# A change to a kernel

A Trainium2 kernel in raw Bass. Each change is traced through the code before it is run; then its result is given, and at the end why.

## The inputs

From the reference program:

~~~python
kernel_name = 'mk_decoder_preln_d1_seqx_r2_1687d3'
~~~

The reference program's inputs, by name, type and shape:

~~~text
x: float32 [16, 100, 512]
ctx_768: float32 [16, 722, 384]
L0_attn_Wq: float32 [512, 512]
L0_attn_bq: float32 [512]
L0_attn_Wk: float32 [512, 512]
L0_attn_bk: float32 [512]
L0_attn_Wv: float32 [512, 512]
L0_attn_bv: float32 [512]
L0_attn_Wo: float32 [512, 512]
L0_attn_bo: float32 [512]
L0_xattn_q_w: float32 [512, 512]
L0_xattn_q_b: float32 [512]
L0_xattn_kv_w: float32 [384, 1024]
L0_xattn_kv_b: float32 [1024]
L0_xattn_proj_w: float32 [512, 512]
L0_xattn_proj_b: float32 [512]
L0_ffn_gate_w: float32 [8, 512]
L0_ffn_gate_b: float32 [8]
L0_ffn_expert_w: float32 [8, 512, 512]
L0_ffn_expert_b: float32 [8, 512]
~~~

## The kernel

This version passes the check below. Parts that the changes do not touch are left out, as marked.

~~~python
from contextlib import ExitStack
import concourse.bass as bass
import numpy as np
from concourse import mybir
F32 = mybir.dt.float32
F16 = mybir.dt.float16
ALU = mybir.AluOpType
ACT = mybir.ActivationFunctionType
AXIS = mybir.AxisListType
P = 128
B, L, D = 16, 100, 512
LC, DC = 722, 384
H, DH = 16, 32
E = 8
T = B * L
KD, KC = D // P, DC // P
HT = P // DH
CT = 6
CW = 121
LCP = CT * CW
HC = LC // 2
HP = LCP // 2
TT = (T + P - 1) // P
TLAST = T - (TT - 1) * P
WSCALE = 32.0
PSCALE = 1.0 / (WSCALE * WSCALE)
SOFT = PSCALE / float(np.sqrt(DH))
EPS = 1e-5
MASKED = -1e30
BANK = 512
# ... lines 31 to 45 left out
    ["X2T", "CV1", "CQ"],
    ["CV2", "CV3"],
    ["CV4"],
    ["CV5"],
# ... lines 50 to 64 stand in the diff
        return len(names), sum(c in SPLIT for c in names)
    def _before(self, which):
        every = [c for step in STEP_CHUNKS for c in step]
# ... lines 68 to 75 stand in the diff
        head = every - 2
        if isinstance(self.n, int):
            start = self._before(0)
        else:
            start = 2 * head + (0 if self.odd else every)
        return (start + self.order.index(chunk)) % 2
    def done(self, chunk):
        return self._before(0) + self.order.index(chunk) + 1
    def high_done(self, chunk):
        return self._before(1) + sum(c in SPLIT for c in self.order[:self.order.index(chunk) + 1])
    def all_before(self):
        return self._before(0)
def build_layer(nc, x, ctx, sWq, sbq, sWk, sbk, sWv, sbv, sWo, sbo, cWq, cbq, cWkv, cbkv, cWp, cbp,
                gW, gb, eW, eb, rope, x2_dram, out):
    with ExitStack() as stack:
        def sb(name, shape, dt=F32):
            return stack.enter_context(nc.sbuf_tensor(name, shape, dt))
        def sem(name):
            return stack.enter_context(nc.semaphore(name))
# ... lines 95 to 98 left out
        ident = sb("ident", [P, P])
# ... lines 100 to 105 left out
        half = sb("half", [P, 1])
# ... lines 107 to 119 left out
        c_raw = sb("c_raw", [CW, CT, DC])
        c_flat = c_raw[:].rearrange("p t c -> p (t c)")
        s_sc = c_flat[0:L, 0:H * L].rearrange("q (g c) -> q g c", g=4)
        s_scT = s_sc.bitcast(F16)
        s_max, s_sum, s_rinv = sb("s_max", [L, H]), sb("s_sum", [L, H]), sb("s_rinv", [L, H])
# ... lines 125 to 131 stand in the diff
        c_rinv = sb("c_rinv", [L, H])
        c_out = sb("c_out", [L, D])
        arena = sb("arena", [P, 2, H, LC], F16)
        stack_k = [arena[0:3 * DH, i] for i in range(2)]
        flat32 = arena[:].rearrange("p a h c -> p (a h c)").bitcast(F32)
        psum = stack.enter_context(nc.psum_tensor("psum", [P, 8, BANK], F32))
# ... lines 138 to 140 left out
        const_loaded, setup_done, ident_done = sem("const_loaded"), sem("setup_done"), sem("ident_done")
        bias_ready_T, bias_done = sem("bias_ready_T"), sem("bias_done")
        raw_loaded = [sem(f"raw_loaded{i}") for i in range(5)]
        raw2_loaded = sem("raw2_loaded")
        wT_ready, wT_high, wT_low = sem("wT_ready"), sem("wT_high"), sem("wT_low")
        w_high, w_low = sem("w_high"), sem("w_low")
        x_loaded, ctx_loaded = sem("x_loaded"), sem("ctx_loaded")
        chunk_ready, chunk_high, chunk_out = sem("chunk_ready"), sem("chunk_high"), sem("chunk_out")
        bn_done, stats_done, ln_shift, ln_rstd, norm_done = (
            sem(n) for n in ("bn_done", "stats_done", "ln_shift", "ln_rstd", "norm_done"))
        x_biased = sem("x_biased")
        qk_rotated, qk_high, qk_split = (sem(n) for n in ("qk_rotated", "qk_high", "qk_split"))
        cq_high, cq_split = sem("cq_high"), sem("cq_split")
        s_max_done, s_shifted, s_exp, s_sum_done, s_rinv_done, s_out_done = (
            sem(n) for n in ("s_max_done", "s_shifted", "s_exp", "s_sum_done", "s_rinv_done", "s_out_done"))
        cq_stacked = [sem(f"cq_stacked{c}") for c in range(HT)]
        k_stacked = [sem(f"k_stacked{c}") for c in range(HT)]
        score_ready, max_done, bias_ready, exp_done = (
            sem(n) for n in ("score_ready", "max_done", "bias_ready", "exp_done"))
        pT_ready, pT_high, pT_low, pT_out, head_done = (
            sem(n) for n in ("pT_ready", "pT_high", "pT_low", "pT_out", "head_done"))
        c_rinv_done, c_summed, c_out_done = sem("c_rinv_done"), sem("c_summed"), sem("c_out_done")
        bv_high, bv_split, bv_ready, bv_folded = (sem(n) for n in ("bv_high", "bv_split", "bv_ready", "bv_folded"))
        x2_stored = sem("x2_stored")
        wait_over = sem("wait_over")
        def wait_alone(engine, semaphore, value):
            engine.wait_ge(semaphore, value)
            if not isinstance(value, int):
                engine.sem_inc(wait_over, 1)
        def split3(pe, out_ap, pairs):
            last = None
            for i, (a, b) in enumerate(pairs):
                for j, (pa, pb) in enumerate(((0, 0), (0, 1), (1, 0))):
# ... lines 174 to 183 stand in the diff
        wT_e = [w_cross["q"], w_cross["p"]]
# ... lines 185 to 191 stand in the diff
        best = sb("best", [P, TT])
        g_now = sb("g_now", [P, 2, TT])
        gT_tok = c_flat[0:E, 0:TT * P].rearrange("e (t p) -> e t p", t=TT)
        e_bias = c_flat[0:E, TT * P:TT * P + D]
        y_zeroed, g_loaded = sem("y_zeroed"), sem("g_loaded")
# ... lines 197 to 212 stand in the diff
                body(2 * i + 1, 1, i, True)
                body(2 * i + 2, 0, i + 1, True)
            for e in range(E - 3, E):
# ... lines 216 to 236 stand in the diff
                n = min(P, T - t * P)
                sp.wait_ge(y_done, TT * (E - 1) + t + 1)
# ... lines 239 to 245 stand in the diff
                pe.wait_ge(e_low, c - 1)
            for o in range(KD):
# ... lines 248 to 352 stand in the diff
            def step(op):
                op.then_inc(route, 1)
                done[0] += 1
# ... lines 356 to 369 stand in the diff
            step(dve.tensor_tensor(gates, gates, over(best), ALU.mult))
            dve.wait_ge(rank_set, E)
            for i in range(2):
                src = gates if i == 0 else tie
                step(dve.tensor_reduce(best[:], src, AXIS.X, ALU.max))
# ... lines 375 to 377 left out
                if i == 0:
                    step(dve.tensor_tensor(picked, first, over(best), ALU.is_equal))
                    step(dve.scalar_tensor_tensor(tie, picked, -4.0, gates, ALU.mult, ALU.add))
                else:
                    step(dve.tensor_tensor(first, first, over(best), ALU.is_equal))
                    step(dve.tensor_tensor(picked, picked, first, ALU.add))
            step(dve.tensor_tensor(gates, gates, picked, ALU.mult))
# ... lines 385 to 411 stand in the diff
            body(Iteration(0, False, tail=False))
            with engine.Fori(0, (peel_from - 1) // 2) as i:
                body(Iteration(2 * i + 1, True))
                body(Iteration(2 * i + 2, False))
            for n in range(peel_from, B):
# ... lines 417 to 421 left out
        def load_ctx(sp, m):
            full = CT - 1
            sp.dma_start(c_raw[:, 0:full], ctx[m, 0:full * CW].rearrange("(t p) c -> p t c", p=CW))\
              .then_inc(ctx_loaded, 16)
            sp.dma_start(c_raw[0:LC - full * CW, full], ctx[m, full * CW:LC]).then_inc(ctx_loaded, 16)
        def sync_iteration(sp, it):
            n, m = it.n, it.n + 1
# ... lines 429 to 434 stand in the diff
            if it.prep:
                odd_m = not it.odd
                if not (isinstance(n, int) and n == B - 2):
                    wait_alone(sp, chunk_out, it.done("OP"))
# ... lines 439 to 441 left out
                wait_alone(sp, chunk_out, it.done(f"CK{2 * KD - 1}"))
                for c in range(HT):
                    for r, part in enumerate((0, 0, 1)):
                        sp.dma_start(stack_k[odd_m][DH * r:DH * (r + 1), c::HT],
                                     split_k[DH * c:DH * (c + 1), part]).then_inc(k_stacked[c], 16)
                wait_alone(sp, cq_split, m + 1)
                for c in range(HT):
# ... lines 449 to 454 stand in the diff
            for i, b in enumerate((sbq, sbk, cbq, cbkv[0:D], sbv, cbkv[D:2 * D])):
                sp.dma_start(b_rows[KD * i:KD * (i + 1)], b.rearrange("(m p) -> m p", p=P)).then_inc(const_loaded, 16)
            for dst, b in ((b_so, sbo), (b_cp, cbp)):
                sp.dma_start(dst[:], b.partition_broadcast(L)).then_inc(const_loaded, 16)
            sp.dma_start(g_bias[:], gb.partition_broadcast(P)).then_inc(const_loaded, 16)
# ... lines 460 to 476 left out
        def pe_chunk(pe, it, name):
# ... lines 478 to 480 left out
            done = it.done(name)
            if not (isinstance(done, int) and done <= 2):
                pe.wait_ge(chunk_out, done - 2)
            last = None
            kind, i = name[:2], int(name[2:]) if name[2:].isdigit() else 0
            if name in ("X1T", "X2T"):
                pe.wait_ge(norm_done, 2 * m + (1 if name == "X1T" else 2))
                for k in range(KD):
                    last = pe.transpose(f[:, k * L:(k + 1) * L], x_norm[:, k * P:(k + 1) * P], ident[0:L, 0:L])
            elif name in ("SQ", "SK", "CQ"):
                pe.wait_ge(chunk_out, it.done("X2T" if name == "CQ" else "X1T"))
                w = w_cross["q"] if name == "CQ" else w_self[name[1].lower()]
                for o in range(KD):
                    last = split3(pe, f[:, o * L:(o + 1) * L],
                                  [(lambda p, k=k: w[:, k, p, o * P:(o + 1) * P], lambda p, k=k: xT[:, p, k])
                                   for k in range(KD)])
            elif name == "SV":
                last = split3(pe, f[0:L, 0:D], [(lambda p, k=k: xT[:, p, k], lambda p, k=k: w_self["v"][:, k, p])
                                                for k in range(KD)])
            elif kind == "SS":
                pe.wait_ge(qk_split, 2 * m + 2)
                rows = slice(DH * i, DH * (i + 1))
                for o in range(KD):
                    for c, (a, b) in enumerate(((QHIGH, KHIGH), (QHIGH, KLOW), (QLOW, KHIGH))):
                        last = pe.matmul(f[0:L, o * L:(o + 1) * L], split_qk[rows, a, o], split_qk[rows, b, o],
                                         start=c == 0, stop=c == 2)
            elif kind == "SP":
                pe.wait_ge(s_exp, 2 * m + i // 2 + 1)
                for j in range(4):
                    last = pe.transpose(f[0:L, j * L:(j + 1) * L], s_sc[:, i, j * L:(j + 1) * L], ident[0:L, 0:L])
            elif kind == "SO":
                pe.wait_ge(chunk_out, it.done("SP3"))
                for j in range(H // 2):
                    h = H // 2 * i + j
                    for p in range(2):
                        c = (p * 4 + h // 4) * L
                        last = pe.matmul(f[0:L, j * 2 * DH:(j + 1) * 2 * DH], s_scT[:, h % 4, c:c + L],
                                         sv[:, h].rearrange("k p d -> k (p d)"), start=p == 0, stop=p == 1)
            elif name in ("OT", "TT"):
# ... lines 520 to 524 left out
                for k in range(KD):
                    last = pe.transpose(f[:, k * L:(k + 1) * L], src[:, k * P:(k + 1) * P], ident[0:L, 0:L])
            elif name in ("OP", "TP"):
                pe.wait_ge(chunk_out, it.done("OT" if name == "OP" else "TT"))
                w = w_self["o"] if name == "OP" else w_cross["p"]
                last = split3(pe, f[0:L, 0:D], [(lambda p, k=k: oT[:, p, k], lambda p, k=k: w[:, k, p])
                                                for k in range(KD)])
            elif kind == "CX":
                pe.wait_ge(ctx_loaded, 16 * 2 * (m + 1))
                k, hf = i // 2, i % 2
                for j in range(3):
                    last = pe.transpose(f[:, j * CW:(j + 1) * CW], c_raw[:, 3 * hf + j, k * P:(k + 1) * P],
                                        ident[0:CW, 0:CW])
            elif kind == "CK":
                pe.wait_ge(chunk_out, it.done("CX5"))
                o, hf = i // 2, i % 2
# ... lines 541 to 546 stand in the diff
                              [(lambda p, k=k: cT[:, k, p, i * CW:(i + 1) * CW],
                                lambda p, k=k: w_kv[:, k, p, D:2 * D]) for k in range(KC)])
            last.then_inc(chunk_ready, 1)
        def pe_scores(pe, n, odd, h):
# ... lines 551 to 553 left out
            if h < HT:
                pe.wait_ge(k_stacked[h], 16 * 3 * (n + 1))
                pe.wait_ge(cq_stacked[h], 16 * 3 * (n + 1))
            for hf in range(2):
                last = pe.matmul(score[h % 2][0:L, hf, 0:HC], stack_q[odd][:, h],
                                 stack_k[odd][:, h, hf * HC:(hf + 1) * HC], start=True, stop=True)
            last.then_inc(score_ready, 1)
        def pe_head_out(pe, n, odd, h):
            pe.wait_ge(pT_out, H * n + h + 1)
            o = OCOL + 2 * DH * (h % 2)
            for t in range(CT):
                for p in range(2):
                    last = pe.matmul(pT[0:L, h % 4 // 2, o:o + 2 * DH], probT[:, p, t * L:(t + 1) * L],
                                     cv[odd][:, t, h].rearrange("k p d -> k (p d)"),
                                     start=t + p == 0, stop=t + p == CT)
            last.then_inc(head_done, 1)
        def pe_transpose_probs(pe, n, h):
# ... lines 571 to 574 left out
            for t in range(CT):
                last = pe.transpose(pT[0:CW, t // 3, (t % 3) * L:(t % 3 + 1) * L],
                                    prob[h % 2][:, t * CW:(t + 1) * CW], ident[0:L, 0:L])
            last.then_inc(pT_ready, 1)
# ... lines 579 to 600 left out
        def _(pe):
            pe.wait_ge(ident_done, 2)
            pe.wait_ge(const_loaded, 16 * 10)
            pe.transpose(psum[:, 7, 0:6 * KD], b_rows[:], ident[0:6 * KD, 0:6 * KD]).then_inc(bias_ready_T, 1)
            raw = flat32[:, 0:5 * KD * D].rearrange("p (w k f) -> p w k f", w=5, k=KD)
            for i in range(4 * KD):
# ... lines 607 to 612 left out
                for o in range(KD):
                    last = pe.transpose(psum[:, i % 8, o * P:(o + 1) * P], raw[:, w, o, k * P:(k + 1) * P], ident[:])
                last.then_inc(wT_ready, 1)
# ... lines 616 to 626 left out
        def act_chunk(act, it, name):
# ... lines 628 to 630 left out
            act.wait_ge(chunk_ready, it.done(name))
            kind, i = name[:2], int(name[2:]) if name[2:].isdigit() else 0
# ... lines 633 to 641 left out
            elif kind == "CX":
                op = act.activation(cT[:, i // 2, 0, (i % 2) * HP:(i % 2 + 1) * HP], f[:, 0:HP], ACT.Copy)
            elif kind == "CK":
                if i == 0 and not (isinstance(it.n, int) and it.n < 0):
                    for c in range(HT):
# ... lines 647 to 652 stand in the diff
        def act_exp(act, n, odd, h):
            act.wait_ge(bias_ready, H * n + h + 1)
            act.activation(prob[h % 2][:, 0:LC].rearrange("q (a k) -> q a k", a=2), score[h % 2][0:L, :, 0:HC],
                           ACT.Exp, bias=c_bias[:, int(odd), h:h + 1], scale=SOFT,
# ... lines 657 to 682 left out
        def _(act):
# ... lines 684 to 689 left out
            act.activation(w_cross["q"][:, :, 0], raw[:, 4], ACT.Copy, scale=WSCALE).then_inc(w_high, 1)
            act.wait_ge(raw2_loaded, 16 * 2)
            act.activation(w_cross["p"][:, :, 0], raw[:, 0], ACT.Copy, scale=WSCALE).then_inc(w_high, 1)
            kv = flat32[:, KD * D:KD * D + KC * 2 * D].rearrange("p (k f) -> p k f", k=KC)
            act.activation(w_kv[:, :, 0], kv, ACT.Copy, scale=WSCALE).then_inc(w_high, 1)
# ... lines 695 to 697 left out
        def dve_chunk(dve, it, name):
# ... lines 699 to 701 left out
            kind, i = name[:2], int(name[2:]) if name[2:].isdigit() else 0
            if name in SPLIT:
                dve.wait_ge(chunk_high, it.high_done(name))
            else:
                dve.wait_ge(chunk_ready, it.done(name))
            def low(dst, src, high):
                return dve.tensor_tensor(dst, src, high, ALU.subtract)
# ... lines 709 to 733 left out
            elif name == "OP":
                dve.wait_ge(x_biased, 2 * m + 1)
                if not (isinstance(n, int) and n < 1):
                    dve.wait_ge(x2_stored, 16 * n)
                op = dve.scalar_tensor_tensor(x_mid[odd_m][:], f[0:L, 0:D], PSCALE, x_in[:], ALU.mult, ALU.add)
            elif name == "TP":
                buf = x_mid[not it.odd]
                dve.wait_ge(x_biased, 2 * n)
                op = dve.scalar_tensor_tensor(buf[:], f[0:L, 0:D], PSCALE, buf[:], ALU.mult, ALU.add)
            elif kind == "CX":
                c = slice((i % 2) * HP, (i % 2 + 1) * HP)
                op = low(cT[:, i // 2, 1, c], f[:, 0:HP], cT[:, i // 2, 0, c])
            elif kind == "CK":
# ... lines 747 to 752 stand in the diff
        def dve_max(dve, n, odd, h):
            g = H * n + h
            dve.wait_ge(score_ready, g + 1)
            if not (isinstance(g, int) and g < 2 * H):
# ... lines 757 to 771 left out
        def dve_heads_sum(dve, n, group):
            dve.wait_ge(head_done, H * n + 4 * group + 4)
            parts = pT[0:L, :, OCOL:OCOL + 4 * DH].rearrange("q a (b p d) -> q a b p d", p=2, d=DH)
            return dve.tensor_reduce(
                c_out[:, 4 * DH * group:4 * DH * (group + 1)].rearrange("q (a b d) -> q a b d", a=2, b=2),
                parts.rearrange("q a b p d -> q a b d p"), AXIS.X, ALU.add)
        def dve_stats(dve, src, count):
            if not (isinstance(count, int) and count < 1):
                dve.wait_ge(ln_shift, 2 * count)
# ... lines 781 to 790 stand in the diff
                    dve.tensor_reduce(s_sum[:, 8 * i:8 * i + 8],
                                      s_sc[:, 2 * i:2 * i + 2].rearrange("q g (j k) -> q (g j) k", j=4),
                                      AXIS.X, ALU.add).then_inc(s_sum_done, 1)
                    if i == 1:
                        dve.wait_ge(s_sum_done, 2 * m + 2)
                        dve.reciprocal(s_rinv[:].rearrange("q (o g) -> q g o", g=HT),
                                       s_sum[:].rearrange("q (g o) -> q g o", g=HT)).then_inc(s_rinv_done, 1)
# ... lines 798 to 823 left out
        def dve_prep(dve, it, name):
            dve_chunk(dve, it, name)
            if name[:2] == "SS":
                i = int(name[2])
                dve.wait_ge(chunk_out, it.done(name))
                dve.tensor_reduce(s_max[:, 4 * i:4 * i + 4], s_sc[:, i].rearrange("q (j k) -> q j k", j=4),
                                  AXIS.X, ALU.max).then_inc(s_max_done, 1)
            if name == "OP":
                dve.wait_ge(chunk_out, it.done("OP"))
                dve_stats(dve, x_mid[not it.odd][:], 2 * (it.n + 1) + 1)
        @block.vector
        def _(dve):
            raw = flat32[:, 0:5 * KD * D].rearrange("p (w k f) -> p w k f", w=5, k=KD)
            dve.memset(ident[:], 0.0).then_inc(ident_done, 1)
            dve.memset(mask[:], 0.0).then_inc(setup_done, 1)
            dve.memset(c_raw[96:CW, CT - 1], 0.0).then_inc(setup_done, 1)
            for i in range(2):
                last = dve.memset(prob[i][:, LC:LCP], 0.0)
            last.then_inc(setup_done, 1)
            dve.memset(half[:], -0.5).then_inc(setup_done, 1)
            for e in range(E):
                dve.memset(rank[:, e:e + 1], float(E - e)).then_inc(rank_set, 1)
# ... lines 846 to 854 left out
            for i in range(4 * KD):
                dve.wait_ge(wT_high, i + 1)
                w = w_self["qkvo"[i // KD]]
                dve.scalar_tensor_tensor(w[:, i % KD, 1], psum[:, i % 8], WSCALE, w[:, i % KD, 0],
                                         ALU.mult, ALU.subtract).then_inc(wT_low, 1)
# ... lines 860 to 871 left out
        def pool_norm(pool, src, count, x_bias):
            wait_alone(pool, stats_done, count + 1)
            pool.tensor_scalar(shift[0:L, 0:1], moments[0:L, 0:1], -1.0, None, ALU.mult).then_inc(ln_shift, 1)
            pool.tensor_scalar(shift[0:L, 1:2], moments[0:L, 1:2], EPS, None, ALU.add).then_inc(ln_shift, 1)
            pool.wait_ge(ln_shift, 2 * count + 2)
            pool.tensor_tensor(rstd[0:L], shift[0:L, 1:2], half[0:L], ALU.pow).then_inc(ln_rstd, 1)
# ... lines 878 to 881 left out
            pool.tensor_tensor(src, src, x_bias[:], ALU.add).then_inc(x_biased, 1)
# ... lines 883 to 886 left out
        def pool_iteration(pool, it):
            n, m = it.n, it.n + 1
            begun = not (isinstance(n, int) and n <= 0)
            if it.prep:
                for i, name in enumerate(("SQ", "SK")):
                    tmp = (tmp_q, tmp_k)[i]
                    pool.wait_ge(chunk_out, it.done(name))
# ... lines 894 to 901 left out
                    else:
                        pool.tensor_copy(split_qk[:, KHIGH], tmp_k[:]).then_inc(qk_high, 1)
                        pool.wait_ge(qk_high, m + 1)
                        pool.tensor_tensor(split_qk[:, KLOW], tmp_k[:], split_qk[:, KHIGH], ALU.subtract)\
                            .then_inc(qk_split, 1)
            if begun:
                pool.wait_ge(c_rinv_done, n)
                pool.wait_ge(pT_out, H * n + 1) if it.cross else pool.wait_ge(c_summed, 1)
# ... lines 910 to 915 stand in the diff
                    scores = s_sc[:, g].rearrange("q (j k) -> q j k", j=4)
                    pool.tensor_tensor(scores, scores, s_max[:, 4 * g:4 * g + 4].unsqueeze(2).to_broadcast([L, 4, L]),
                                       ALU.subtract).then_inc(s_shifted, 1)
                for i in range(2):
                    pool.wait_ge(s_rinv_done, m + 1)
                    pool.wait_ge(chunk_out, it.done(f"SO{i}"))
                    heads = s_out[:, i * D // 2:(i + 1) * D // 2].rearrange("q (h d) -> q h d", h=H // 2)
                    pool.tensor_tensor(heads, heads, s_rinv[:, i * H // 2:(i + 1) * H // 2].unsqueeze(2)
                                       .to_broadcast([L, H // 2, DH]), ALU.mult).then_inc(s_out_done, 1)
                pool_norm(pool, x_mid[not it.odd][:], 2 * m + 1, b_cp)
                wait_alone(pool, chunk_out, it.done("CQ"))
# ... lines 927 to 930 left out
        def _(pool):
            pool.wait_ge(ident_done, 1)
            pool.affine_select(out=ident[:], in_=ident[:], compare_op=ALU.not_equal, fill=1.0, base=0,
                               pattern=[[-1, P]], channel_multiplier=1).then_inc(ident_done, 1)
            pool.wait_ge(setup_done, 4)
            pool.affine_select(out=mask[:], in_=mask[:], compare_op=ALU.is_ge, fill=MASKED, base=0,
                               pattern=[[-1, L]], channel_multiplier=1).then_inc(setup_done, 1)
# ... lines 938 to 944 stand in the diff
        "L0_ffn_expert_b"]
def rotation_table():
    i = np.arange(DH // 2, dtype=np.float32)
    theta = np.arange(L, dtype=np.float32)[None, :] * np.power(np.float32(10000.0), -2.0 * i / DH,
                                                               dtype=np.float32)[:, None]
    both = (np.cos(theta) + np.sin(theta)).astype(np.float32)
# ... lines 951 to 966 left out
~~~

## The check

Each version is built for the chip and then run in the instruction-level simulator with its race detector on. The run must end, and the outputs must be finite and agree with the reference within bounds. A version can fail by a data race, a semaphore race, a deadlock, NaN or inf, wrong values, a read of memory that it has not written, or a refusal by the build. The simulator fills memory that was never written with NaN and refuses most reads of bytes that still belong to an earlier tile. The race detector takes semaphore waits and drains, with what follows from them, as order. Queue order serves between TensorE's matmuls and transposes, except in the row-tile case below; on another engine it does not order a compute instruction's write after an earlier compute instruction's read, whatever the distance. It also counts as data races, when nothing orders them, two engines on one PSUM bank and 32-partition quadrant, reads included; two matmuls from different row tiles of one tiling mode into one bank and quadrant; and two Pool instructions in which different Q7 cores both read or both write the same 16 partitions, the cores being counted from each operand's start partition. A wait on an engine's compute instruction covers its earlier compute instructions. Most reads of SBUF or PSUM bytes last written under another tensor's name are refused, padding included.

## Change 1, to the kernel above

~~~diff
--- before.py
+++ after.py
@@ -50,15 +50,23 @@
 ]
 EXP_STEPS = (5, 6)
 SUM_STEPS = (6, 7)
+EARLY = 11
+FFN_CHUNKS = {
+    B - 1: {0: ["FG0", "FW0"], 1: ["FW1"], 2: ["FW2", "FW3"], **{t + 3: [f"FX{t}"] for t in range(EARLY)}},
+    B: {0: ["FL0"], 15: [f"FX{t}" for t in range(EARLY, TT)] + ["FL1"]},
+}
 PE_ORDER = "S0OT123"
 ACT_ORDER = "0PE123"
 DVE_ORDER = "M0L123"
 SPLIT = ("X1T", "SV", "SP0", "SP1", "SP2", "SP3", "OT", "X2T", "TT") + tuple(
-    [f"CX{c}" for c in range(6)] + [f"CK{c}" for c in range(8)] + [f"CV{c}" for c in range(6)])
+    [f"CX{c}" for c in range(6)] + ["FG0"] + [f"FW{k}" for k in range(KD)] + [f"FX{t}" for t in range(TT)] + [f"CK{c}" for c in range(8)] + [f"CV{c}" for c in range(6)])
 class Iteration:
     def __init__(self, n, odd, cross=True, prep=True, tail=True):
         self.n, self.odd, self.cross, self.prep, self.tail = n, odd, cross, prep, tail
         self.steps = [[c for c in step if (tail if c in ("TT", "TP") else prep)] for step in STEP_CHUNKS]
+        if isinstance(n, int):
+            for step, chunks in FFN_CHUNKS.get(n, {}).items():
+                self.steps[step] = self.steps[step] + chunks
         self.order = [c for step in self.steps for c in step]
     @staticmethod
     def _count(names):
@@ -68,8 +76,9 @@
         head = self._count([c for c in every if c not in ("TT", "TP")])[which]
         each = self._count(every)[which]
         if isinstance(self.n, int):
+            last = ["TT", "TP"] + [c for step in FFN_CHUNKS[B - 1].values() for c in step]
             return 0 if self.n < 0 else head if self.n == 0 else (
-                2 * head + (min(self.n, B - 1) - 1) * each + (self.n - B + 1 > 0) * self._count(["TT", "TP"])[which])
+                2 * head + (min(self.n, B - 1) - 1) * each + (self.n - B + 1 > 0) * self._count(last)[which])
         return 2 * head + (self.n - 1) * each
     def bank(self, chunk):
         every = sum(len(s) for s in STEP_CHUNKS)
@@ -125,7 +134,8 @@
         oT = xT
         cT = sb("cT", [P, KC, 2, LCP], F16)
         split_k = sb("split_k", [P, 2, KD, LC], F16)
-        cv = [sb(f"cv{i}", [CW, CT, H, 2, DH], F16) for i in range(2)]
+        cv_all = [sb(f"cv{i}", [P, CT * H * 2 * DH], F16) for i in range(2)]
+        cv = [c[0:CW].rearrange("k (t h p d) -> k t h p d", t=CT, h=H, p=2) for c in cv_all]
         prob = [sb(f"prob{i}", [L, LCP]) for i in range(2)]
         probT = sb("probT", [CW, 2, CT * L], F16)
         c_max, c_bias, c_sum = (sb(n, [L, 2, H]) for n in ("c_max", "c_bias", "c_sum"))
@@ -174,10 +184,13 @@
                     last = pe.matmul(out_ap, a(pa), b(pb), start=(i == 0 and j == 0),
                                      stop=(i == len(pairs) - 1 and j == 2))
             return last
-        xT3 = arena[:].rearrange("p a h c -> p (a h c)")[:, 0:2 * KD * TT * P]\
-            .rearrange("p (s k t) -> p s k t", s=2, k=KD)
-        raw_e = [flat32[:, KD * TT * P + i * KD * D:KD * TT * P + (i + 1) * KD * D]
-                 .rearrange("p (o h) -> p o h", o=KD) for i in range(2)]
+        arena16 = arena[:].rearrange("p a h c -> p (a h c)")
+        xT3 = [(arena16[:, t * 2 * D:(t + 1) * 2 * D] if t < EARLY
+                else cv_all[0][:, 2 * KD * D + (t - EARLY) * 2 * D:2 * KD * D + (t - EARLY + 1) * 2 * D])
+               .rearrange("p (s k t) -> p s k t", s=2, k=KD) for t in range(TT)]
+        k_flat = split_k[:].rearrange("p s k c -> p (s k c)").bitcast(F32)
+        raw_e = [r.rearrange("p (o h) -> p o h", o=KD)
+                 for r in (k_flat[:, 5 * TT * E:5 * TT * E + KD * D], cv_all[0].bitcast(F32)[:, 0:KD * D])]
         self32 = w_self_all[:].rearrange("p w k s f -> p (w k s f)").bitcast(F32)
         y = self32[:, 0:TT * D].rearrange("p (t d) -> p t d", t=TT)
         y_norm = [self32[:, (TT + i) * D:(TT + i + 1) * D] for i in range(2)]
@@ -185,7 +198,6 @@
         stats3, moments3 = sb("stats3", [P, 2, 6]), sb("moments3", [P, TT, 2])
         rstd3, nmean3 = sb("rstd3", [P, TT]), sb("nmean3", [P, TT])
         g_raw, g_T, g_bias = x_in[0:E], sb("g_T", [P, 2, KD, E], F16), sb("g_bias", [P, E])
-        k_flat = split_k[:].rearrange("p s k c -> p (s k c)").bitcast(F32)
         gates, picked, first, tie, g_scaled = (
             k_flat[:, i * TT * E:(i + 1) * TT * E].rearrange("p (t e) -> p t e", e=E) for i in range(5))
         rank = sb("rank", [P, E])
@@ -197,16 +209,14 @@
         y_loaded = [sem(f"y_loaded{t}") for t in range(TT)]
         e_loaded = [sem(f"e_loaded{i}") for i in range(2)]
         f_bn, f_stats, f_half, f_rstd, f_norm = (sem(n) for n in ("f_bn", "f_stats", "f_half", "f_rstd", "f_norm"))
-        f_T, f_high, f_low = sem("f_T"), sem("f_high"), sem("f_low")
-        gT_ready, gT_high, gT_low = sem("gT_ready"), sem("gT_high"), sem("gT_low")
-        logits_ready, route, g_exp = sem("logits_ready"), sem("route"), sem("g_exp")
+        route, g_exp = sem("route"), sem("g_exp")
         tokT_ready, tokT_out, eb_ready, eb_out = (sem(n) for n in ("tokT_ready", "tokT_out", "eb_ready", "eb_out"))
         e_T, e_high, e_low = sem("e_T"), sem("e_high"), sem("e_low")
         g_now_set, y_ready, y_done, y_stored = (sem(n) for n in ("g_now_set", "y_ready", "y_done", "y_stored"))
         rank_set = sem("rank_set")
         last_it = Iteration(B, False, cross=False, prep=False)
-        ALL_CHUNKS = last_it.all_before() + 2
-        ROUTED = 21
+        ALL_CHUNKS = last_it.all_before() + len(last_it.order)
+        ROUTED = 20
         def experts(engine, body):
             body(0, 0, 0, True)
             with engine.Fori(0, (E - 4) // 2) as i:
@@ -216,21 +226,19 @@
                 body(e, e % 2, e // 2, e < E - 1)
         def load_expert(sp, e, odd):
             sp.dma_start(raw_e[odd], eW[e].rearrange("(o p) h -> p o h", p=P)).then_inc(e_loaded[odd], 16)
+        def load_y(sp, t):
+            n = min(P, T - t * P)
+            sp.wait_ge(x2_stored, 16 * ((t * P + n - 1) // L + 1))
+            if t == TT - 1:
+                sp.wait_ge(y_zeroed, 1)
+            sp.dma_start(y[0:n, t], x2_dram.rearrange("b l d -> (b l) d")[t * P:t * P + n]).then_inc(y_loaded[t], 16)
         def ffn_sync(sp):
             sp.wait_ge(chunk_out, ALL_CHUNKS)
-            sp.wait_ge(x2_stored, 16 * B)
-            sp.wait_ge(y_zeroed, 1)
-            sp.dma_start(g_raw, gW).then_inc(g_loaded, 16)
-            sp.dma_start(e_bias, eb).then_inc(g_loaded, 16)
-            for t in range(TT):
-                n = min(P, T - t * P)
-                sp.dma_start(y[0:n, t], x2_dram.rearrange("b l d -> (b l) d")[t * P:t * P + n]).then_inc(y_loaded[t], 16)
-                if t == 3:
-                    load_expert(sp, 0, 0)
-            load_expert(sp, 1, 1)
             def next_raw(e, odd, pair, more):
-                if not isinstance(e, int) or e < E - 2:
-                    wait_alone(sp, e_low, KD * (e + 1))
+                if isinstance(e, int) and e == 0:
+                    load_expert(sp, 2, 0)
+                elif not isinstance(e, int) or e < E - 2:
+                    wait_alone(sp, e_low, KD * e)
                     load_expert(sp, e + 2, odd)
             experts(sp, next_raw)
             for t in range(TT):
@@ -239,7 +247,7 @@
                 sp.dma_start(out.rearrange("b l d -> (b l) d")[t * P:t * P + n], y[0:n, t]).then_inc(y_stored, 16)
             sp.wait_ge(y_stored, 16 * TT)
         def pe_expert_T(pe, e, odd, pair, k):
-            c = KD * e + k
+            c = KD * (e - 1) + k
             if k == 0:
                 pe.wait_ge(e_loaded[odd], 16 * (pair + 1))
             if not (isinstance(c, int) and c < 2):
@@ -248,105 +256,70 @@
                 last = pe.transpose(psum[:, 4 + k % 2, o * P:(o + 1) * P], raw_e[odd][:, o, k * P:(k + 1) * P], ident[:])
             last.then_inc(e_T, 1)
         def ffn_tensor(pe):
-            pe.wait_ge(chunk_out, ALL_CHUNKS)
-            pe.wait_ge(g_loaded, 32)
-            for k in range(KD):
-                last = pe.transpose(psum[:, 7, k * E:(k + 1) * E], g_raw[:, k * P:(k + 1) * P], ident[0:E, 0:E])
-            last.then_inc(gT_ready, 1)
-            pe.wait_ge(gT_low, 1)
-            for t in range(TT):
-                pe.wait_ge(f_norm, t + 1)
-                if t >= 4:
-                    pe.wait_ge(f_low, t - 3)
-                for k in range(KD):
-                    last = pe.transpose(psum[:, t % 4, k * P:(k + 1) * P], y_norm[t % 2][:, k * P:(k + 1) * P], ident[:])
-                last.then_inc(f_T, 1)
-                if t >= 1:
-                    pe_logits(pe, t - 1)
-            pe_logits(pe, TT - 1).then_inc(logits_ready, 1)
-            for k in range(KD):
-                pe_expert_T(pe, 0, 0, 0, k)
-            pe.wait_ge(route, ROUTED)
-            for t in range(TT):
-                if t >= 4 and t % 4 == 0:
-                    pe.wait_ge(tokT_out, t // 4)
-                last = pe.transpose(psum[0:E, 6, (t % 4) * P:(t % 4 + 1) * P], gates[:, t], ident[:])
-                if t % 4 == 3 or t == TT - 1:
-                    last.then_inc(tokT_ready, 1)
-            for t in range(TT):
-                pe.wait_ge(tokT_out, t // 4 + 1)
+            def tile(e, odd, t):
+                c = TT * e + t
+                if not (isinstance(e, int) and c < 4):
+                    pe.wait_ge(y_done, c - 1 if t < 2 and not odd else c - 3)
+                split3(pe, psum[:, (t + odd) % 4, 0:D],
+                       [(lambda p, k=k: xT3[t][:, p, k], lambda p, k=k: wT_e[odd][:, k, p])
+                        for k in range(KD)]).then_inc(y_ready, 1)
+            def bias(t):
                 if t >= 2:
                     pe.wait_ge(eb_out, t - 1)
-                pe.matmul(psum[:, 2 + t % 2, 0:D], gT_tok[:, t], e_bias, start=True, stop=True).then_inc(eb_ready, 1)
+                pe.matmul(psum[:, 6 + t % 2, 0:D], gT_tok[:, t], e_bias, start=True, stop=True).then_inc(eb_ready, 1)
+            def expert_0():
+                for t in range(4):
+                    tile(0, 0, t)
+                    if t == 1:
+                        pe_expert_T(pe, 1, 1, 0, 0)
+                pe.wait_ge(route, ROUTED)
+                for t in range(TT):
+                    if t % 4 == 0 and t >= 8:
+                        pe.wait_ge(tokT_out, t // 4 - 1)
+                    last = pe.transpose(psum[0:E, 6 + t // 4 % 2, (t % 4) * P:(t % 4 + 1) * P], gates[:, t], ident[:])
+                    if t % 4 == 3 or t == TT - 1:
+                        last.then_inc(tokT_ready, 1)
+                for t in range(4, TT):
+                    tile(0, 0, t)
+                    if t % 3 == 1:
+                        pe_expert_T(pe, 1, 1, 0, t // 3)
+                    if t == 5:
+                        pe.wait_ge(tokT_out, (TT + 3) // 4)
+                        pe.wait_ge(g_loaded, 32)
+                    for b in bias_tiles(t):
+                        bias(b)
             def expert(e, odd, pair, more):
+                if isinstance(e, int) and e == 0:
+                    return expert_0()
                 for t in range(TT):
-                    c = TT * e + t
                     if t == 0:
-                        pe.wait_ge(e_low, KD * (e + 1))
-                    if not (isinstance(e, int) and c < 2):
-                        pe.wait_ge(y_done, c - 1)
-                    split3(pe, psum[:, (t + odd) % 4, 0:D],
-                           [(lambda p, k=k: xT3[:, p, k, t * P:(t + 1) * P], lambda p, k=k: wT_e[odd][:, k, p])
-                            for k in range(KD)]).then_inc(y_ready, 1)
+                        pe.wait_ge(e_low, KD * e)
+                    tile(e, odd, t)
                     if more and t % 3 == 1 and t // 3 < KD:
                         pe_expert_T(pe, e + 1, 1 - odd, pair + odd, t // 3)
-            pe.wait_ge(eb_out, TT)
+            pe.wait_ge(chunk_out, ALL_CHUNKS)
             experts(pe, expert)
-        def pe_logits(pe, t):
-            pe.wait_ge(f_low, t + 1)
-            return split3(pe, psum[:, 7, 64 + t * E:64 + (t + 1) * E],
-                          [(lambda p, k=k: xT3[:, p, k, t * P:(t + 1) * P], lambda p, k=k: g_T[:, p, k])
-                           for k in range(KD)])
+        def bias_tiles(t):
+            return range(2 * (t - 6), min(2 * (t - 5), TT)) if t >= 6 else ()
         def ffn_scalar(act):
-            act.wait_ge(gT_ready, 1)
-            act.activation(g_T[:, 0].rearrange("p k e -> p (k e)"), psum[:, 7, 0:KD * E], ACT.Copy, scale=WSCALE)\
-               .then_inc(gT_high, 1)
-            for t in range(TT):
-                act.wait_ge(f_T, t + 1)
-                act.activation(xT3[:, 0, :, t * P:(t + 1) * P], psum[:, t % 4].rearrange("p (k t) -> p k t", k=KD),
-                               ACT.Copy).then_inc(f_high, 1)
             def expert_high(e, odd, k):
-                act.wait_ge(e_T, KD * e + k + 1)
+                act.wait_ge(e_T, KD * (e - 1) + k + 1)
                 act.activation(wT_e[odd][:, k, 0], psum[:, 4 + k % 2], ACT.Copy, scale=WSCALE).then_inc(e_high, 1)
-            for k in range(KD):
-                expert_high(0, 0, k)
-            act.wait_ge(route, 3)
-            act.activation(gates, gates, ACT.Exp).then_inc(g_exp, 1)
-            for i in range((TT + 3) // 4):
-                act.wait_ge(tokT_ready, i + 1)
-                n = min(4, TT - 4 * i)
-                act.activation(gT_tok[:, 4 * i:4 * i + n].rearrange("e t p -> e (t p)"), psum[0:E, 6, 0:n * P],
-                               ACT.Copy).then_inc(tokT_out, 1)
-            experts(act, lambda e, odd, pair, more: [expert_high(e + 1, 1 - odd, k) for k in range(KD)] if more else None)
+            def expert(e, odd, pair, more):
+                for k in range(KD if more else 0):
+                    expert_high(e + 1, 1 - odd, k)
+                    if isinstance(e, int) and e == 0 and k == 0:
+                        act.wait_ge(route, 2)
+                        act.activation(gates, gates, ACT.Exp).then_inc(g_exp, 1)
+                        for i in range((TT + 3) // 4):
+                            act.wait_ge(tokT_ready, i + 1)
+                            n = min(4, TT - 4 * i)
+                            act.activation(gT_tok[:, 4 * i:4 * i + n].rearrange("e t p -> e (t p)"),
+                                           psum[0:E, 6 + i % 2, 0:n * P], ACT.Copy).then_inc(tokT_out, 1)
+            experts(act, expert)
         def ffn_vector(dve):
-            dve.wait_ge(chunk_out, ALL_CHUNKS)
-            dve.memset(y[TLAST:P, TT - 1], 0.0).then_inc(y_zeroed, 1)
-            dve.wait_ge(gT_high, 1)
-            dve.scalar_tensor_tensor(g_T[:, 1].rearrange("p k e -> p (k e)"), psum[:, 7, 0:KD * E], WSCALE,
-                                     g_T[:, 0].rearrange("p k e -> p (k e)"), ALU.mult, ALU.subtract)\
-               .then_inc(gT_low, 1)
-            for t in range(TT):
-                dve.wait_ge(y_loaded[t], 16)
-                if t >= 2:
-                    dve.wait_ge(f_stats, t - 1)
-                dve.bn_stats(stats3[:, t % 2], y[:, t]).then_inc(f_bn, 1)
-                dve.wait_ge(f_bn, t + 1)
-                dve.bn_aggr(moments3[:, t], stats3[:, t % 2]).then_inc(f_stats, 1)
-            def low(t):
-                dve.wait_ge(f_high, t + 1)
-                dve.tensor_tensor(xT3[:, 1, :, t * P:(t + 1) * P], psum[:, t % 4].rearrange("p (k t) -> p k t", k=KD),
-                                  xT3[:, 0, :, t * P:(t + 1) * P], ALU.subtract).then_inc(f_low, 1)
-            dve.wait_ge(f_rstd, 1)
-            for t in range(TT):
-                if t >= 2:
-                    dve.wait_ge(f_T, t - 1)
-                dve.tensor_scalar(y_norm[t % 2], y[:, t], nmean3[:, t:t + 1], rstd3[:, t:t + 1], ALU.add, ALU.mult)\
-                   .then_inc(f_norm, 1)
-                if t >= 1:
-                    low(t - 1)
-            low(TT - 1)
             def expert_low(e, odd, k):
-                dve.wait_ge(e_high, KD * e + k + 1)
+                dve.wait_ge(e_high, KD * (e - 1) + k + 1)
                 dve.scalar_tensor_tensor(wT_e[odd][:, k, 1], psum[:, 4 + k % 2], WSCALE, wT_e[odd][:, k, 0],
                                          ALU.mult, ALU.subtract).then_inc(e_low, 1)
             done = [0]
@@ -356,14 +329,9 @@
                 dve.wait_ge(route, done[0])
             def over(a):
                 return a[:].unsqueeze(2).to_broadcast([P, TT, E])
-            dve.wait_ge(logits_ready, 1)
-            step(dve.scalar_tensor_tensor(gates, psum[:, 7, 64:64 + TT * E].rearrange("p (t e) -> p t e", e=E),
-                                          1.0 / WSCALE, g_bias[:].unsqueeze(1).to_broadcast([P, TT, E]),
-                                          ALU.mult, ALU.add))
+            dve.wait_ge(chunk_out, ALL_CHUNKS)
             step(dve.tensor_reduce(best[:], gates, AXIS.X, ALU.max))
             step(dve.tensor_tensor(gates, gates, over(best), ALU.subtract))
-            for k in range(KD):
-                expert_low(0, 0, k)
             dve.wait_ge(g_exp, 1)
             step(dve.tensor_reduce(best[:], gates, AXIS.X, ALU.add))
             step(dve.reciprocal(best[:], best[:]))
@@ -385,27 +353,43 @@
             step(dve.tensor_scalar(g_scaled, gates, 1.0 / WSCALE, None, ALU.mult))
             step(dve.tensor_copy(g_now[:, 0], g_scaled[:, :, 0]))
             assert done[0] == ROUTED
-            for t in range(TT):
-                dve.wait_ge(eb_ready, t + 1)
-                dve.tensor_tensor(y[:, t], psum[:, 2 + t % 2, 0:D], y[:, t], ALU.add).then_inc(eb_out, 1)
+            def tile(e, odd, t):
+                dve.wait_ge(y_ready, TT * e + t + 1)
+                dve.scalar_tensor_tensor(y[:, t], psum[:, (t + odd) % 4, 0:D], g_now[:, odd, t:t + 1], y[:, t],
+                                         ALU.mult, ALU.add).then_inc(y_done, 1)
+            def expert_0():
+                for t in range(TT):
+                    tile(0, 0, t)
+                    if t % 3 == 1 and t // 3 < KD:
+                        expert_low(1, 1, t // 3)
+                    for b in bias_tiles(t):
+                        dve.wait_ge(eb_ready, b + 1)
+                        dve.wait_ge(y_done, b + 1)
+                        dve.tensor_tensor(y[:, b], psum[:, 6 + b % 2, 0:D], y[:, b], ALU.add).then_inc(eb_out, 1)
+                dve.wait_ge(eb_out, TT)
             def expert(e, odd, pair, more):
-                dve.wait_ge(y_done, TT * e) if not isinstance(e, int) or e > 0 else None
+                if isinstance(e, int) and e == 0:
+                    return expert_0()
+                dve.wait_ge(y_done, TT * e)
                 dve.tensor_copy(g_now[:, odd], g_scaled[:, :, e]).then_inc(g_now_set, 1)
-                dve.wait_ge(g_now_set, e + 1)
+                dve.wait_ge(g_now_set, e)
                 for t in range(TT):
-                    dve.wait_ge(y_ready, TT * e + t + 1)
-                    dve.scalar_tensor_tensor(y[:, t], psum[:, (t + odd) % 4, 0:D], g_now[:, odd, t:t + 1], y[:, t],
-                                             ALU.mult, ALU.add).then_inc(y_done, 1)
+                    tile(e, odd, t)
                     if more and t % 3 == 1 and t // 3 < KD:
                         expert_low(e + 1, 1 - odd, t // 3)
-            dve.wait_ge(eb_out, TT)
             experts(dve, expert)
-        def ffn_gpsimd(pool):
-            pool.wait_ge(f_stats, TT)
-            pool.tensor_scalar(nmean3[:], moments3[:, :, 0], -1.0, None, ALU.mult).then_inc(f_half, 1)
-            pool.tensor_scalar(rstd3[:], moments3[:, :, 1], EPS, None, ALU.add).then_inc(f_half, 1)
-            pool.wait_ge(f_half, 2)
-            pool.tensor_tensor(rstd3[:], rstd3[:], half[:].to_broadcast([P, TT]), ALU.pow).then_inc(f_rstd, 1)
+        def ffn_norm(pool, it, t):
+            pool.wait_ge(f_stats, t + 1)
+            pool.tensor_scalar(nmean3[:, t:t + 1], moments3[:, t, 0:1], -1.0, None, ALU.mult).then_inc(f_half, 1)
+            pool.tensor_scalar(rstd3[:, t:t + 1], moments3[:, t, 1:2], EPS, None, ALU.add).then_inc(f_half, 1)
+            pool.wait_ge(f_half, 2 * t + 2)
+            pool.tensor_tensor(rstd3[:, t:t + 1], rstd3[:, t:t + 1], half[:], ALU.pow).then_inc(f_rstd, 1)
+            pool.wait_ge(f_rstd, t + 1)
+            if t >= 2:
+                before = it if f"FX{t - 2}" in it.order else Iteration(B - 1, True, prep=False)
+                pool.wait_ge(chunk_out, before.done(f"FX{t - 2}"))
+            pool.tensor_scalar(y_norm[t % 2], y[:, t], nmean3[:, t:t + 1], rstd3[:, t:t + 1], ALU.add, ALU.mult)\
+                .then_inc(f_norm, 1)
         def pipeline(engine, body):
             peel_from = B - 3
             body(Iteration(-1, True, cross=False, tail=False))
@@ -429,6 +413,13 @@
             if it.tail:
                 wait_alone(sp, chunk_out, it.done("TP"))
                 sp.dma_start(x2_dram[n - 1], x_mid[1 if not it.odd else 0][:]).then_inc(x2_stored, 16)
+                if isinstance(n, int) and n == B - 1:
+                    sp.wait_ge(head_done, H * n)
+                    load_expert(sp, 1, 1)
+                    load_y(sp, EARLY - 1)
+                elif isinstance(n, int) and n == B:
+                    for t in range(EARLY, TT):
+                        load_y(sp, t)
             if it.prep and not (isinstance(n, int) and n == B - 2):
                 wait_alone(sp, chunk_out, it.done("SO1"))
                 load_ctx(sp, n + 2)
@@ -449,6 +440,16 @@
                     for r, slot in enumerate((QHIGH, QLOW, QHIGH)):
                         sp.dma_start(stack_q[odd_m][DH * r:DH * (r + 1), c::HT],
                                      split_qk[DH * c:DH * (c + 1), slot]).then_inc(cq_stacked[c], 16)
+            if isinstance(n, int) and n == B - 2:
+                for c in range(HT):
+                    sp.wait_ge(k_stacked[c], 16 * 3 * B)
+                sp.wait_ge(chunk_out, it.done("OP"))
+                load_expert(sp, 0, 0)
+                sp.dma_start(g_raw, gW).then_inc(g_loaded, 16)
+                for t in range(EARLY - 1):
+                    load_y(sp, t)
+                sp.wait_ge(g_loaded, 16)
+                sp.dma_start(e_bias, eb).then_inc(g_loaded, 16)
         @block.sync
         def _(sp):
             sp.dma_start(rope_t[:], rope).then_inc(const_loaded, 16)
@@ -541,6 +542,23 @@
                 last = split3(pe, f[:, 0:HC],
                               [(lambda p, k=k: w_kv[:, k, p, o * P:(o + 1) * P],
                                 lambda p, k=k: cT[:, k, p, hf * HC:(hf + 1) * HC]) for k in range(KC)])
+            elif kind == "FG":
+                pe.wait_ge(g_loaded, 16)
+                for k in range(KD):
+                    last = pe.transpose(f[:, k * E:(k + 1) * E], g_raw[:, k * P:(k + 1) * P], ident[0:E, 0:E])
+            elif kind == "FW":
+                pe.wait_ge(e_loaded[0], 16)
+                for o in range(KD):
+                    last = pe.transpose(f[:, o * P:(o + 1) * P], raw_e[0][:, o, i * P:(i + 1) * P], ident[:])
+            elif kind == "FX":
+                pe.wait_ge(f_norm, i + 1)
+                for k in range(KD):
+                    last = pe.transpose(f[:, k * P:(k + 1) * P], y_norm[i % 2][:, k * P:(k + 1) * P], ident[:])
+            elif kind == "FL":
+                pe.wait_ge(chunk_out, it.all_before() if i == 0 else it.done(f"FX{TT - 1}"))
+                for t in (range(EARLY) if i == 0 else range(EARLY, TT)):
+                    last = split3(pe, f[:, t * E:(t + 1) * E],
+                                  [(lambda p, k=k: xT3[t][:, p, k], lambda p, k=k: g_T[:, p, k]) for k in range(KD)])
             elif kind == "CV":
                 pe.wait_ge(chunk_out, it.done("CX5"))
                 last = split3(pe, f[0:CW, 0:D],
@@ -647,6 +665,12 @@
                         act.wait_ge(k_stacked[c], 16 * 3 * (it.n + 1))
                 op = act.activation(split_k[:, 0, i // 2, (i % 2) * HC:(i % 2 + 1) * HC], f[:, 0:HC],
                                     ACT.Identity, bias=b_part[:, 3, i // 2:i // 2 + 1])
+            elif kind == "FG":
+                op = act.activation(g_T[:, 0].rearrange("p k e -> p (k e)"), f[:, 0:KD * E], ACT.Copy, scale=WSCALE)
+            elif kind == "FW":
+                op = act.activation(wT_e[0][:, i, 0], f[:, 0:D], ACT.Copy, scale=WSCALE)
+            elif kind == "FX":
+                op = act.activation(xT3[i][:, 0].rearrange("p k t -> p (k t)"), f[:, 0:KD * P], ACT.Copy)
             elif kind == "CV":
                 op = act.activation(cv[not it.odd][:, i, :, 0], f[0:CW, 0:D].rearrange("k (h d) -> k h d", h=H), ACT.Copy)
             op.then_inc(chunk_high, 1)
@@ -747,6 +771,21 @@
                 c = slice((i % 2) * HC, (i % 2 + 1) * HC)
                 op = dve.scalar_tensor_tensor(split_k[:, 1, i // 2, c], f[:, 0:HC], b_part[:, 3, i // 2:i // 2 + 1],
                                               split_k[:, 0, i // 2, c], ALU.add, ALU.subtract)
+            elif kind == "FG":
+                op = dve.scalar_tensor_tensor(g_T[:, 1].rearrange("p k e -> p (k e)"), f[:, 0:KD * E], WSCALE,
+                                              g_T[:, 0].rearrange("p k e -> p (k e)"), ALU.mult, ALU.subtract)
+            elif kind == "FW":
+                op = dve.scalar_tensor_tensor(wT_e[0][:, i, 1], f[:, 0:D], WSCALE, wT_e[0][:, i, 0],
+                                              ALU.mult, ALU.subtract)
+            elif kind == "FX":
+                op = low(xT3[i][:, 1].rearrange("p k t -> p (k t)"), f[:, 0:KD * P],
+                         xT3[i][:, 0].rearrange("p k t -> p (k t)"))
+            elif kind == "FL":
+                t = slice(0, EARLY) if i == 0 else slice(EARLY, TT)
+                op = dve.scalar_tensor_tensor(gates[:, t], f[:, t.start * E:t.stop * E]
+                                              .rearrange("p (t e) -> p t e", e=E), 1.0 / WSCALE,
+                                              g_bias[:].unsqueeze(1).to_broadcast([P, t.stop - t.start, E]),
+                                              ALU.mult, ALU.add)
             elif kind == "CV":
                 op = low(cv[odd_m][:, i, :, 1], f[0:CW, 0:D].rearrange("k (h d) -> k h d", h=H), cv[odd_m][:, i, :, 0])
             op.then_inc(chunk_out, 1)
@@ -781,10 +820,24 @@
             dve.bn_stats(stats[0:L], src).then_inc(bn_done, 1)
             wait_alone(dve, bn_done, count + 1)
             dve.bn_aggr(moments[0:L], stats[0:L]).then_inc(stats_done, 1)
+        def ffn_stats(dve, t):
+            dve.wait_ge(y_loaded[t], 16)
+            if t >= 2:
+                dve.wait_ge(f_stats, t - 1)
+            dve.bn_stats(stats3[:, t % 2], y[:, t]).then_inc(f_bn, 1)
+            dve.wait_ge(f_bn, t + 1)
+            dve.bn_aggr(moments3[:, t], stats3[:, t % 2]).then_inc(f_stats, 1)
         def dve_iteration(dve, it):
             n, m = it.n, it.n + 1
             begun = not (isinstance(n, int) and n <= 0)
             for h in range(H):
+                if isinstance(n, int) and n == B - 1 and h < EARLY:
+                    ffn_stats(dve, h)
+                    if h == 0:
+                        dve.memset(y[TLAST:P, TT - 1], 0.0).then_inc(y_zeroed, 1)
+                elif isinstance(n, int) and n == B and h == H - 1:
+                    for t in range(EARLY, TT):
+                        ffn_stats(dve, t)
                 if h in SUM_STEPS and it.prep:
                     i = SUM_STEPS.index(h)
                     dve.wait_ge(s_exp, 2 * m + i + 1)
@@ -910,6 +963,9 @@
                 heads = c_out[:].rearrange("q (h d) -> q h d", h=H)
                 pool.tensor_tensor(heads, heads, c_rinv[:].unsqueeze(2).to_broadcast([L, H, DH]), ALU.mult)\
                     .then_inc(c_out_done, 1)
+            if isinstance(n, int) and n >= B - 1:
+                for t in (range(EARLY) if n == B - 1 else range(EARLY, TT)):
+                    ffn_norm(pool, it, t)
             if it.prep:
                 for g in range(4):
                     pool.wait_ge(s_max_done, 4 * m + g + 1)
@@ -938,7 +994,6 @@
             pool.wait_ge(bv_folded, 2)
             pool_norm(pool, x_in[:], 0, b_so)
             pipeline(pool, lambda it: pool_iteration(pool, it))
-            ffn_gpsimd(pool)
 _INS = ["x", "ctx_768", "L0_attn_Wq", "L0_attn_bq", "L0_attn_Wk", "L0_attn_bk", "L0_attn_Wv", "L0_attn_bv",
         "L0_attn_Wo", "L0_attn_bo", "L0_xattn_q_w", "L0_xattn_q_b", "L0_xattn_kv_w", "L0_xattn_kv_b",
         "L0_xattn_proj_w", "L0_xattn_proj_b", "L0_ffn_gate_w", "L0_ffn_gate_b", "L0_ffn_expert_w",
~~~

### Trace

1. The hunks, in order.
- Constants: `FFN_CHUNKS` adds FG0, FW0-3, FX0-10 to iteration 15 and FL0, FX11, FX12, FL1 to iteration 16. `SPLIT` gains FG, FW, FX.
- `_before`: iteration 16 now counts all chunks of 15.
- `cv_all`: 128 partitions, flat; `cv` is a view of 121 of them.
- `xT3` becomes 13 views in `arena` and `cv_all[0]`; `raw_e` moves to `split_k` and `cv_all[0]`.
- - Semaphores f_T, f_high, f_low, gT_*, logits_ready go; `ROUTED` 20; `ALL_CHUNKS` by length.
- `load_y`, `ffn_sync`: earlier loads, shifted e_low counts.
- `ffn_tensor`, `ffn_scalar`, `ffn_vector`: expert 0 precedes and overlaps routing and bias; banks 0-3 tiles, 4-5 weights, 6-7 tokens and bias.
- `ffn_norm` on Pool per tile, `ffn_stats` on DVE per tile; FG/FW/FX/FL in `pe_chunk`, `act_chunk`, `dve_chunk`.
- `sync_iteration`: loads at n = 14, 15, 16.

2. Views. `arena16` has 2*16*722 = 23104 columns; tiles 0-10 end at 11*1024 = 11264, inside half 0 (11552). `cv_all` has 6*16*2*32 = 6144 fp16; raw_e[1] takes 4096 and tiles 11, 12 take 4096:6144. `split_k` is 2888 fp32; raw_e[0] is 520:2568, and `gates` to `g_scaled` are 0:520. No overlap. Per-partition space does not grow.

3. Are those bytes free? Half 0 of `arena` is `stack_k[0]`, last read by scores of n = 14; FX0 comes on PE in iteration 15, and ACT writes after its `chunk_ready`, which covers the earlier PE work. `cv[0]` is last read for n = 14: `sp.wait_ge(head_done, H * n)` is 240, every head of n = 0..14, before `load_expert(sp, 1, 1)`. `split_k` is read by stacking DMAs: `sp.wait_ge(k_stacked[c], 16 * 3 * B)` is the full count. `y` lies over the self weights; `sp.wait_ge(chunk_out, it.done("OP"))` follows their last PE read. `g_raw` is x_in, last read by that OP. `e_bias` is columns 1664:2176 of c_raw, clear of s_sc (0:1600); CX reads ended before CK7, which sp awaited. wT_e[0] is w_cross q, last used by CQ of iteration 14.

4. x2 loads. t = 9 ends at row 1279 and needs 13 stores; iteration 14 has issued 14. Can two stores in flight share the count? The DVE line `dve.wait_ge(x2_stored, 16 * n)` in OP drains all n earlier stores before the next TP, so they never overlap, and sp has seen OP. t = 10 needs 15 stores, issued just before in iteration 15; t = 11 and 12 need 16, issued in iteration 16. All are full counts. Tile 12's rows 64-127 come from the memset, and its load waits `y_zeroed`. `g_loaded` has 16 awaited before the second DMA. No semaphore race.

5. Counts. Before 15: 2*head + 14*each. Before 16: that plus TT, TP and iteration 15's FFN names, in both counters. `high_done` sums SPLIT names; FL is outside SPLIT, so DVE takes `chunk_ready`. The orders select up to four chunks per step by digit as their strings read; step 15 of iteration 16 gets three. The dispatch loops and STEP_CHUNKS are left out in part, so this is a reading. ROUTED was 21 with the logits step; that step left, giving 20, and ACT's wait 3 becomes 2.

6. Can iteration 15 deadlock? DVE does stats t at the start of step t; Pool norm t waits `f_stats` t+1 and, for t >= 2, FX(t-2), which sits at step t+1; PE needs norm t at step t+3. Pool first waits `c_rinv_done` 15 and `pT_out` 241, which DVE gives behind head 0's low part. FX0 at step 3 needs norm 0, so head 0 must be transposed ahead of it on PE. The lines that place that transpose are left out. Stats 10 at step 10 need TP of that iteration; OP's x2 wait puts TP before OP, and its exact step is unseen. Pool blocks nothing else once c_out is scaled. Iteration 16: stats 11 and 12 at step 15, FX after them in that step, norm 12 waits FX10. It closes as far as printed.

7. Pool and DVE hazards. `pool.wait_ge(f_half, 2 * t + 2)`, then pow, then `f_rstd` before the scalars are used. y_norm[t%2] is rewritten only after FX(t-2) left. Every Pool operand starts at partition 0, so cores match. On DVE, `f_bn` and `f_stats` waits guard stats3; the Trainium skill's VectorE page says that queue order does not make a read after write safe, and these waits supply it. The added instructions have legal memories: no Pool operand is in PSUM, and each DVE instruction has one PSUM input.

8. FL. FL0 waits `it.all_before()`, so g_T and tiles 0-10 are complete; FL1 waits FX12. Each t is an accumulation group in one bank, run one after another at disjoint columns. A later start clears bits only, as the Trainium skill's PSUM page states, so finished sums survive. Gates 0:11 and 11:13 are both written before `dve.wait_ge(chunk_out, ALL_CHUNKS)` releases the first reduce.

9. Expert PSUM banks. Expert 0, c = 4: waits y_done 1, tile 0 left bank 0. e = 1, t = 0, c = 13: bank 1, last tile 9, needs 10 = c-3. e = 2, t = 0, c = 26: bank 0, last c = 24, needs 25 = c-1. t = 1, c = 27: bank 1, last c = 25, needs 26 = c-1. t = 2: bank 2, last c = 22, needs 23; waits 25. All closed. Banks 6, 7: tokens t = 8 waits tokT_out 1, t = 12 waits 2; bias starts after tokT_out 4, and bias b waits eb_out b-1.

10. Expert 0 order. PE does tiles 0-3 and T(1, k=0), then awaits route 20. ACT's exp waits e_T 1 (sent after tile 1) and route 2; DVE then reaches 20. Tile 4 needs y_done 1, which DVE gives after routing. `bias_tiles`: t = 6 gives 0, 1; t = 12 gives 12; thirteen in all, in the same order on both engines. DVE adds bias b after `y_done` b+1 and ends with `eb_out` 13, before expert 1 rewrites y.

11. Weights. T for expert e counts KD*(e-1)+k: k = 2 of expert 1 waits e_low 1. Tile (e, 0) waits 4e. raw_e[0] reloads with expert 2 after ALL_CHUNKS; e_loaded[0] becomes 32 and PE asks 16*(0+1+1) = 32. Expert 3 waits e_low 4, then e_loaded[1] reaches 32, which expert 2's call asks. ACT writing wT_e[1], w_cross p, comes after TP of iteration 16 via e_T. Closed.

12. One build question: `cv_all[0].bitcast(F32)` calls bitcast on a tensor handle, where other lines slice first. No printed line settles it.

13. Weighing: the riskiest new access is the DMA into `cv_all[0]` in iteration 15, closed by `sp.wait_ge(head_done, H * n)`. What stays open is the left-out step placement and the handle's bitcast; no printed line fails. The forecast is a pass.

Verdict before the run: it passes the check (chance of passing: 77 in 100).

### Result

The version passed the check.

## Why change 1 passed

A near version failed with a data race:

~~~text
PsumBankConflict: PSUM bank conflict (core 0): DVE READ(psum) and the earlier PE WRITE(psum) both use PSUM bank 0, partitions 0-31, and nothing orders them: the earlier instruction is PE instruction #12786 and engine DVE is only synchronized with PE instructions through #12767.
Prior Instruction I-7045 :  PE Matmult out=[dt.float32@psum_set:[[4096, 128], [1, 512]]] in=[dt.float16@w_cross_q_set+2048:[[4096, 128], [1, 512]], dt.float16@arena_set+256:[[23104, 128], [1, 128]]] start_tensor_calc=False stop_tensor_calc=False tile_size=(128, 128) tile_position=(0, 0) 
[cut]
~~~

From that version to this one:

~~~diff
--- before.py
+++ after.py
@@ -53,5 +53,5 @@
 EARLY = 11
 FFN_CHUNKS = {
-    B - 1: {0: ["FG0", "FW0"], 1: ["FW1"], 2: ["FW2"], 3: ["FW3"], **{t + 3: [f"FX{t}"] for t in range(EARLY)}},
+    B - 1: {0: ["FG0", "FW0"], 1: ["FW1"], 2: ["FW2", "FW3"], **{t + 3: [f"FX{t}"] for t in range(EARLY)}},
     B: {0: ["FL0"], 15: [f"FX{t}" for t in range(EARLY, TT)] + ["FL1"]},
 }
@@ -260,5 +260,5 @@
                 c = TT * e + t
                 if not (isinstance(e, int) and c < 4):
-                    pe.wait_ge(y_done, c - 3)
+                    pe.wait_ge(y_done, c - 1 if t < 2 and not odd else c - 3)
                 split3(pe, psum[:, (t + odd) % 4, 0:D],
                        [(lambda p, k=k: xT3[t][:, p, k], lambda p, k=k: wT_e[odd][:, k, p])
@@ -286,4 +286,5 @@
                     if t == 5:
                         pe.wait_ge(tokT_out, (TT + 3) // 4)
+                        pe.wait_ge(g_loaded, 32)
                     for b in bias_tiles(t):
                         bias(b)
~~~

The place most easily broken is the four-bank rotation at an odd-to-even expert change. Tiles use bank `(t + odd) % 4`, and 13 tiles per expert is not a multiple of 4.

Expert 2, tile 0 is c = 26 in bank 0. That bank was last written by expert 1's tile 11, c = 24, so the write needs `y_done` 25 = c - 1. Tile 1 (c = 27) meets bank 1's c = 25 and needs 26. `pe.wait_ge(y_done, c - 1 if t < 2 and not odd else c - 3)` gives exactly these. Even-to-odd changes and later tiles need only c - 3.

The near version waited for c - 3, which is 23 and 24 here. Its message names PE writing bank 0 from `w_cross_q_set+2048` and `arena_set+256`: an even expert's weights and tile 0, both at k = 2. The DVE read is likely the accumulate of the preceding odd expert's tile 11; the printed message does not name it. The deciding rule, that two engines on one bank and quadrant must be ordered, comes from the message and the Trainium skill's PSUM page.

The near version also lacked the printed `pe.wait_ge(g_loaded, 32)` before the bias matmuls read `e_bias`. A failure from that alone was not run.

On a chip. No chip run of this version is shown, and a pass in the simulator leaves that open.

The trace in hindsight. The forecast was right. Step 9 decided it: its counts 25 and 26 recount correctly.

Step 4 is false for the last pair of stores: "drains all n earlier stores before the next TP, so they never overlap". Iteration 15 has `prep=False`, so no OP drains store 15 before iteration 16's TP; `load_y(sp, EARLY - 1)`, waiting for 16*15 on sp before store 16 is issued, keeps them apart.

Steps 4 and 10 never tie the `e_bias` read to `pe.wait_ge(g_loaded, 32)`, the wait that covers it.

Step 7's "each DVE instruction has one PSUM input" holds only as at most one: the added `bn_stats`, `bn_aggr` and `memset` read nothing from PSUM. The conclusion that the memories are legal stands.

Steps 5 and 6 rested on left-out dispatch lines and step placement. The pass settles those doubts for the simulator, and shows that step 12's bitcast on `cv_all[0]` builds.

To carry over. When a PSUM bank rotation is offset per expert and the tile count is not a multiple of the bank count, recompute the last user of each bank at both parities of the changeover, not only inside one expert.
